# A change to a kernel

A Trainium2 kernel in raw Bass. Each change is traced through the code before it is run; then its result is given, and at the end why.

## The inputs

From the reference program:

~~~python
kernel_name = 'mk_xattn_ffn_d2_seqx_r8_77e9d5'
~~~

The reference program's inputs, by name, type and shape:

~~~text
x: float32 [4, 256, 256]
itok_BxS_13_99985: int32 [4, 256]
ctx_2048: float32 [4, 256, 256]
L0_ffn_weight: bfloat16 [256, 256]
L1_xattn_Wq: float32 [256, 256]
L1_xattn_bq: float32 [256]
L1_xattn_Wkv: float32 [256, 512]
L1_xattn_bkv: float32 [512]
L1_xattn_Wp: float32 [256, 256]
L1_xattn_bp: float32 [256]
L1_ffn_weight: float32 [256, 256]
L1_ffn_bias: float32 [256]
~~~

## The kernel

This version passes the check below. Parts that the changes do not touch are left out, as marked.

~~~python
from contextlib import ExitStack
import concourse.bass as bass
from concourse import mybir
P = 128
F32 = mybir.dt.float32
BF16 = mybir.dt.bfloat16
I16 = mybir.dt.int16
I32 = mybir.dt.int32
ALU = mybir.AluOpType
ACT = mybir.ActivationFunctionType
AX = mybir.AxisListType
EPS = 1e-5
ROUND = 1.5 * 2.0 ** 23
E4M3_MAX = 448.0
E4M3_MIN_NORMAL = 2.0 ** -6
E4M3_ROUND = 1.5 * 2.0 ** 20
LN255 = 5.541263545158426
VOCAB = 12500
FIRST_MAINS = 3
QT_BY_DVE = (5, 7)
KEY_PARTS = (4, 7)
NORM_AT = 4
PARTS = 3
def build(nc, x, tok, ctx_in, w8, wq, bq, wkv, bkv, wp, bp, wt, bt, scratch, out):
    T = x.shape[0] * x.shape[1]
    D = x.shape[2]
    NT = T // P
    NK = ctx_in.shape[0] * ctx_in.shape[1]
    KT = NK // P
    E = ctx_in.shape[0]
    C = D // P
    H = 16
    HD = D // H
    NP = H // 2
    PER = VOCAB // E
    SCALE = 1.0 / HD ** 0.5
    assert (T, D, NK, E) == (1024, 256, 1024, 4)
    x_v = x.rearrange("b s d -> (b s) d").rearrange("(p t) d -> p t d", t=NT)
    out_rows = out.rearrange("b s d -> (b s) d")
    sorted_v = scratch.rearrange("(t p) d -> p t d", p=P)
    tok_v = tok.rearrange("b s -> (b s)").rearrange("(p t) -> p t", t=NT)
    ctx_v = ctx_in.rearrange("e r d -> (e r) d").rearrange("(r p) d -> p r d", p=P)
    with ExitStack() as st:
        def sb(name, shape, dt=F32):
            return st.enter_context(nc.sbuf_tensor(name, shape, dt))
        def sem(name):
            return st.enter_context(nc.semaphore(name))
        xs = sb("xs", [P, NT, D])
        hs = sb("hs", [P, NT, D])
        tokens = sb("tokens", [P, NT], I32)
        tri = sb("tri", [P, P])
        colsum = sb("colsum", [E * NT, P])
        ranks = sb("ranks", [P, E, NT])
        dest_f = sb("dest_f", [P, NT])
        dest = sb("dest", [P, NT], I32)
        starts = sb("starts", [P, E])
        rowid_i = sb("rowid_i", [P, 2, NT], I32)
        rowid = sb("rowid", [P, 2, NT])
        expert = sb("expert", [P, 2, NT])
        is_main = sb("is_main", [P, NT])
        not_main = sb("not_main", [P, NT])
        extra = sb("extra", [P, E - 1, NT])
        clamped = sb("clamped", [P, E - 1])
        tile_expert = sb("tile_expert", [P, NT], I32)
        start_tile = sb("start_tile", [P, E - 1], I32)
        extra_h = sb("extra_h", [P, E - 1, D])
        extra_mask = sb("extra_mask", [P, E - 1])
        token_of = sb("token_of", [P, NT], I32)
        ge = sb("ge", [P, E - 1, NT])
        mask = sb("mask", [P, E, NT])
        ctx = sb("ctx", [P, KT, D])
        ctxT = sb("ctxT", [P, C, NK])
        wkv_s = sb("wkv_s", [P, C, 2 * D])
        wq_s = sb("wq_s", [P, C, D])
        wp_s = sb("wp_s", [P, C, D])
        w8_s = sb("w8_s", [P, C, D], BF16)
        wt_s = sb("wt_s", [P, C, D])
        bkv_b = sb("bkv_b", [P, 2 * D])
        bq_b = sb("bq_b", [P, D])
        bp_b = sb("bp_b", [P, D])
        bt_b = sb("bt_b", [P, D])
        identf = sb("identf", [P, P])
        identb = sb("identb", [P, P], BF16)
        onesf = sb("onesf", [P, P])
        ln255 = sb("ln255", [P, 1])
        warm = sb("warm", [P, 2])
        half = sb("half", [P, NT])
        kv = sb("kv", [P, KT, 2 * D])
        kmax = sb("kmax", [P, KT, H])
        kscale = sb("kscale", [P, KT, H])
        kinv = sb("kinv", [P, KT, H])
        kq = sb("kq", [P, KT, H, HD])
        krest = sb("krest", [P, KT, H, HD])
        ksplit = sb("ksplit", [P, KT * H, 4, HD], BF16)
        keysT = sb("keysT", [P, H, NK], BF16)
        vmax = sb("vmax", [P, D])
        vmaxT = sb("vmaxT", [P, C])
        vscT = sb("vscT", [P, C])
        vinvT = sb("vinvT", [P, C])
        vdiag = sb("vdiag", [P, C, P])
        vinv = sb("vinv", [P, D])
        vq = sb("vq", [P, KT, D])
        vals = sb("vals", [P, KT, D], BF16)
        wamax = sb("wamax", [P, 1])
        w1 = sb("w1", [1, 2])
        w8scale = sb("w8scale", [P, 1])
        w8inv = sb("w8inv", [P, 1])
        w8t = sb("w8t", [P, C * D])
        w8e = sb("w8e", [P, C * D])
        w8q = sb("w8q", [P, C, D], BF16)
        w8T = sb("w8T", [P, C, D], BF16)
        thr = sb("thr", [P, C])
        nthr = sb("nthr", [P, C])
        wlow = sb("wlow", [P, C, D])
        wtern = sb("wtern", [P, C, D])
        wtT = sb("wtT", [P, C, D])
        stats = sb("stats", [P, NT, 6])
        mv = sb("mv", [P, NT, 2])
        vareps = sb("vareps", [P, NT])
        rstd = sb("rstd", [P, NT])
        nmr = sb("nmr", [P, NT])
        hT = sb("hT", [P, 2, 2 * C, P])
        zz = sb("zz", [P, 2, D])
        sig = sb("sig", [P, 2, D])
        gu = sb("gu", [P, 2, D])
        guT = sb("guT", [P, 2, C, P])
        hmax = sb("hmax", [P, NT])
        hmax1 = sb("hmax1", [P, 1])
        h1 = sb("h1", [1, 2])
        hscale = sb("hscale", [P, 1])
        hinv = sb("hinv", [P, 1])
        sab = sb("sab", [P, 1])
        G = 2
        NG = NT // G
        fe = sb("fe", [P, 2, G * D])
        h8 = sb("h8", [P, 2, G * D], BF16)
        h8T = sb("h8T", [P, 2, G * C, P], BF16)
        o8 = sb("o8", [P, 2, G * D], BF16)
        record = ksplit[:, :, :, :].rearrange("p a s d -> p (a s d)").bitcast(F32)[:, 0:NT * (D + 1)].rearrange(
            "p (t d) -> p t d", d=D + 1)
        qraw = kq
        qmax = sb("qmax", [P, NT, H])
        qscale = sb("qscale", [P, NT, H])
        qinv = sb("qinv", [P, NT, H])
        qint = ksplit[:, :, :, :].rearrange("p (t h) s d -> p t h (s d)", h=H)
        qT = kv[:, :, :].bitcast(BF16).rearrange("p t (j q) -> p t j q", q=P)
        nmax = sb("nmax", [P, 4])
        ebias = sb("ebias", [P, 4])
        qcur = sb("qcur", [P, H])
        prob = sb("prob", [P, 2, NK], I16)
        probT = sb("probT", [P, 2, KT, P], BF16)
        lsum = sb("lsum", [P, NT, H])
        linv = sb("linv", [P, H])
        att = krest[:, :, :, :].rearrange("p t h d -> p t (h d)")
        attT = sb("attT", [P, 2, 2 * C, P])
        x4 = vq
        ps = st.enter_context(nc.psum_tensor("ps", [P, 8, 512], F32))
        TRB = [4, 5]
        KVB = [6, 7, 2, 3]
        NS = 3
        T_all = ps[:, 6, :].bitcast(BF16)
        PV = ps[:, 7, 0:D]
        ld_ctx = [sem("ld_ctx0"), sem("ld_ctx1")]
        ld_x, ld_tok, ld_wkv, ld_bkv = sem("ld_x"), sem("ld_tok"), sem("ld_wkv"), sem("ld_bkv")
        ld_w8, ld_wt, ld_wq, ld_wp, ld_b = sem("ld_w8"), sem("ld_wt"), sem("ld_wq"), sem("ld_wp"), sem("ld_b")
        scattered, ld_sorted, ld_order = sem("scattered"), sem("ld_sorted"), sem("ld_order")
        stored = sem("stored")
        consts, idents = sem("consts"), sem("idents")
        dve_done, act_done, pool_done = sem("dve_done"), sem("act_done"), sem("pool_done")
        mask_ready, colsum_full, colsum_ready = sem("mask_ready"), sem("colsum_full"), sem("colsum_ready")
        ranks_full, dest_ready, rowid_ready = sem("ranks_full"), sem("dest_ready"), sem("rowid_ready")
        sched_ready, extra_ready = sem("sched_ready"), sem("extra_ready")
        ctxT_full, ctxT_by_dve, ctxT_by_act = sem("ctxT_full"), sem("ctxT_by_dve"), sem("ctxT_by_act")
        kv_full, kv_ready = sem("kv_full"), sem("kv_ready")
        wide_full, wide_used = sem("wide_full"), sem("wide_used")
        w_ready = sem("w_ready")
        sums1_ready, rstd_ready, h_ready = sem("sums1_ready"), sem("rstd_ready"), sem("h_ready")
        sums2_ready, rstd2, h2_ready = sem("sums2_ready"), sem("rstd2"), sem("h2_ready")
        sums3_ready, rstd3, h3_ready = sem("sums3_ready"), sem("rstd3"), sem("h3_ready")
        sums4_ready, rstd4, h4_ready = sem("sums4_ready"), sem("rstd4"), sem("h4_ready")
        hT_full, hT_ready, z_full = sem("hT_full"), sem("hT_ready"), sem("z_full")
        sig_ready, gu_ready, guT_full, guT_ready = sem("sig_ready"), sem("gu_ready"), sem("guT_full"), sem("guT_ready")
        y_full, y_added = sem("y_full"), sem("y_added")
        kround, kd_ready, krest1 = sem("kround"), sem("kd_ready"), sem("krest1")
        khi, kmid, klo = sem("khi"), sem("kmid"), sem("klo")
        keysT_full, keysT_even, keysT_odd = sem("keysT_full"), sem("keysT_even"), sem("keysT_odd")
        vmax_ready, vdiag_ready, vn_ready, vals_ready = sem("vmax_ready"), sem("vdiag_ready"), sem("vn_ready"), sem("vals_ready")
        scaled_wp = sem("scaled_wp")
        hmax_ready, hinv_ready, hdiv_ready = sem("hmax_ready"), sem("hinv_ready"), sem("hdiv_ready")
        h8_ready, h8T_full, h8T_ready = sem("h8_ready"), sem("h8T_full"), sem("h8T_ready")
        o8_full, o8_ready, x2_ready = sem("o8_full"), sem("o8_ready"), sem("x2_ready")
        h3T_full, h3T_ready, q_full, qraw_ready = sem("h3T_full"), sem("h3T_ready"), sem("q_full"), sem("qraw_ready")
        qinv_ready, qint_ready, qcopy_ready = sem("qinv_ready"), sem("qint_ready"), sem("qcopy_ready")
        qT_full, qT_by_act, qT_by_dve = sem("qT_full"), sem("qT_by_act"), sem("qT_by_dve")
        s_full, max_ready, scaled_max, bias_ready = sem("s_full"), sem("max_ready"), sem("scaled_max"), sem("bias_ready")
        exp_done, t_full, pv_done = sem("exp_done"), sem("t_full"), sem("pv_done")
        probT_by_dve, probT_by_act = sem("probT_by_dve"), sem("probT_by_act")
        qcur_ready, linv_ready, att_ready, x3b_ready = sem("qcur_ready"), sem("linv_ready"), sem("att_ready"), sem("x3b_ready")
        attT_full, attT_ready, proj_full = sem("attT_full"), sem("attT_ready"), sem("proj_full")
        h4T_full, h4T_ready, tern_full, x4_ready = sem("h4T_full"), sem("h4T_ready"), sem("tern_full"), sem("x4_ready")
        def dve_moves(u):
            return u % 2 == 0
        DM = sum(dve_moves(u) for u in range(H))
        AM = H - DM
        def moved(eng, t, u):
            if dve_moves(u):
                eng.wait_ge(probT_by_dve, t * DM + sum(dve_moves(i) for i in range(u + 1)))
            else:
                eng.wait_ge(probT_by_act, t * AM + sum(not dve_moves(i) for i in range(u + 1)))
        def before(t, u, d=1):
            return (t, u - d) if u >= d else (t - 1, u - d + H)
        def count(t, u):
            return t * H + (u + 1)
        def first_tile(t):
            return isinstance(t, int) and t == 0
        def score_buffer(k, u):
            return (k * H + u) % NS
        def score_banks(k, u):
            first = 2 * score_buffer(k, u)
            return ps[:, first:first + 2, :].rearrange("p a n -> p (a n)")
        def tiles(engine, body):
            assert (NT - 2) % NS == 0
            body(0, 0)
            with engine.Fori(0, (NT - 2) // NS) as turn:
                for k in range(NS):
                    body(turn * NS + (1 + k), (1 + k) % NS)
            body(NT - 1, (NT - 1) % NS)
        job_list = [("main", t) for t in range(FIRST_MAINS)] + [("extra", e) for e in range(1, E)]
        job_list += [("main", t) for t in range(FIRST_MAINS, NT)]
        JOBS = len(job_list)
        def sums_step(t):
            return FIRST_MAINS + E + 1 + t // 2 if t <= FIRST_MAINS else t + E + 1
        def tiles_at(step):
            return [t for t in range(NT) if sums_step(t) == step]
        def key_bank(j):
            return 2 + j % 4
        TURN_BANKS = [4, 5, 2, 3]
        PRODUCT_BANKS = [0, 1, 6, 7]
        block = st.enter_context(nc.Block())
        @block.sync
        def _(sp):
            for g in range(2):
                sp.dma_start(ctx[:, 4 * g:4 * g + 4, :], ctx_v[:, 4 * g:4 * g + 4, :]).then_inc(ld_ctx[g], 16)
            sp.dma_start(wkv_s[:, :, :], wkv.rearrange("(c p) n -> p c n", p=P)).then_inc(ld_wkv, 16)
            sp.dma_start(w8_s[:, :, :], w8.rearrange("(c p) n -> p c n", p=P)).then_inc(ld_w8, 16)
            sp.dma_start(wt_s[:, :, :], wt.rearrange("(c p) n -> p c n", p=P)).then_inc(ld_wt, 16)
            sp.dma_start(wq_s[:, :, :], wq.rearrange("(c p) n -> p c n", p=P)).then_inc(ld_wq, 16)
            sp.dma_start(wp_s[:, :, :], wp.rearrange("(c p) n -> p c n", p=P)).then_inc(ld_wp, 16)
            for b_s, b in ((bq_b, bq), (bp_b, bp), (bt_b, bt)):
                sp.dma_start(b_s[:, :], b.partition_broadcast(P)).then_inc(ld_b, 16)
            sp.wait_ge(scattered, 16 * NT)
            sp.dma_start(xs[:, :, :], sorted_v[:, :, 0:D]).then_inc(ld_sorted, 16)
            sp.dma_start(token_of[:, :].unsqueeze(2), sorted_v[:, :, D:D + 1].bitcast(I32),
                         allow_slow_non_contiguous=True).then_inc(ld_order, 16)
        @block.gpsimd
        def _(pool):
            n = [0]
            def step(ins):
                n[0] += 1
                ins.then_inc(pool_done, 1)
                pool.wait_ge(pool_done, n[0])
            g = nc.gpsimd
            g.memset(identf[:, :], 0.0).then_inc(consts, 1)
            g.memset(identb[:, :], 0.0).then_inc(consts, 1)
            g.memset(onesf[:, :], 1.0).then_inc(consts, 1)
            g.memset(half[:, :], -0.5).then_inc(consts, 1)
            g.memset(ln255[:, :], LN255).then_inc(consts, 1)
            pool.wait_ge(consts, 5)
            for m in (identf, identb):
                g.affine_select(out=m[:, :], in_=m[:, :], compare_op=ALU.not_equal, fill=1.0, base=0,
                                pattern=[[-1, P]], channel_multiplier=1).then_inc(idents, 1)
            g.affine_select(out=tri[:, :], in_=onesf[:, :], compare_op=ALU.is_gt, fill=0.0, base=0,
                            pattern=[[1, P]], channel_multiplier=-1).then_inc(idents, 1)
            g.iota(record[:, :, D:D + 1].bitcast(I32), [[1, NT]], base=0, channel_multiplier=NT).then_inc(rowid_ready, 1)
            g.iota(rowid_i[:, 0, :], [[P, NT]], base=0, channel_multiplier=1).then_inc(rowid_ready, 1)
            g.iota(rowid_i[:, 1, :], [[P, NT]], base=0, channel_multiplier=0).then_inc(rowid_ready, 1)
            pool.wait_ge(rowid_ready, 3)
            g.tensor_copy(rowid[:, :, :], rowid_i[:, :, :]).then_inc(rowid_ready, 1)
            pool.wait_ge(dest_ready, 1)
            pool.wait_ge(ld_x, 16)
            for t in range(NT):
                g.indirect_dma_start(scratch, bass.IndirectOffsetOnAxis(ap=dest[:, t:t + 1], axis=0),
                                     record[:, t, :], None).then_inc(scattered, 16)
            g.memset(keysT[:, :, :].bitcast(F32), 0.0).then_inc(consts, 1)
            def inverse_root(lo, hi, signal=None):
                step(g.tensor_scalar(vareps[:, lo:hi], mv[:, lo:hi, 1], EPS, None, ALU.add))
                root = g.tensor_tensor(rstd[:, lo:hi], vareps[:, lo:hi], half[:, 0:hi - lo], ALU.pow)
                if signal is None:
                    step(root)
                else:
                    root.then_inc(signal, 1)
            pool.wait_ge(sums1_ready, 1)
            inverse_root(0, NT, rstd_ready)
            pool.wait_ge(h_ready, NT)
            pool.wait_ge(sched_ready, 1)
            for e in range(E - 1):
                b = pool.value_load(start_tile[0:1, e:e + 1], min_val=0, max_val=NT - 1)
                g.tensor_copy(extra_h[:, e, :], hs[:, b, :]).then_inc(extra_ready, 1)
                g.tensor_copy(extra_mask[:, e:e + 1], extra[:, e, b].unsqueeze(1)).then_inc(extra_ready, 1)
            g.memset(ksplit[:, :, PARTS, :], 0.0).then_inc(consts, 1)
            k3 = krest[:, :, :, :].rearrange("p r h d -> p (r h) d")
            pool.wait_ge(kround, 2)
            g.tensor_tensor(krest[:, :, :, :], kq[:, :, :, :],
                            kscale[:, :, :].unsqueeze(3).broadcast_to([P, KT, H, HD]), ALU.mult).then_inc(kd_ready, 1)
            pool.wait_ge(khi, 2)
            g.tensor_tensor(k3, k3, ksplit[:, :, 0, :], ALU.subtract).then_inc(krest1, 1)
            for t in range(NT):
                pool.wait_ge(sums2_ready, t + 1)
                inverse_root(t, t + 1)
                step(g.tensor_tensor(nmr[:, t:t + 1], mv[:, t, 0:1], rstd[:, t:t + 1], ALU.mult))
                g.tensor_scalar(nmr[:, t:t + 1], nmr[:, t:t + 1], -1.0, None, ALU.mult).then_inc(rstd2, 1)
            pool.wait_ge(kmid, 2)
            g.tensor_tensor(ksplit[:, :, 2, :], k3, ksplit[:, :, 1, :], ALU.subtract).then_inc(klo, 1)
            pool.wait_ge(wide_used, 5)
            g.tensor_tensor(vq[:, :, :], kv[:, :, D:2 * D],
                            vinv[:, :].unsqueeze(1).broadcast_to([P, KT, D]), ALU.mult).then_inc(vn_ready, 1)
            for k in range(2):
                pool.wait_ge(sums3_ready, k + 1)
                inverse_root(k * NT // 2, (k + 1) * NT // 2, rstd3)
            def exp_bias(t, u):
                pool.wait_ge(max_ready, count(t, u))
                if not (first_tile(t) and u < 4):
                    pool.wait_ge(exp_done, count(*before(t, u, 4)))
                slot = slice(u % 4, u % 4 + 1)
                g.tensor_tensor(ebias[:, slot], nmax[:, slot], qcur[:, u:u + 1], ALU.mult).then_inc(scaled_max, 1)
                pool.wait_ge(scaled_max, count(t, u))
                g.tensor_tensor(ebias[:, slot], ebias[:, slot], ln255[:, 0:1], ALU.add).then_inc(bias_ready, 1)
            def attention(t, k):
                if not first_tile(t):
                    pool.wait_ge(bias_ready, t * H)
                g.tensor_copy(qcur[:, :], qscale[:, t, :]).then_inc(qcur_ready, 1)
                pool.wait_ge(qcur_ready, t + 1)
                for u in range(H):
                    exp_bias(t, u)
                    if u == H // 2:
                        g.tensor_tensor(xs[:, t, :], xs[:, t, :], bp_b[:, :], ALU.add).then_inc(x3b_ready, 1)
            pool.wait_ge(ld_b, 48)
            pool.wait_ge(qinv_ready, 2)
            tiles(pool, attention)
            def fourth_root(g2):
                pool.wait_ge(sums4_ready, g2 + 1)
                inverse_root(G * g2, G * g2 + G, rstd4)
            def scatter_output(g2):
                pool.wait_ge(x4_ready, g2 + 1)
                for t in range(G * g2, G * g2 + G):
                    g.indirect_dma_start(out_rows, bass.IndirectOffsetOnAxis(ap=token_of[:, t:t + 1], axis=0),
                                         x4[:, t, :], None).then_inc(stored, 16)
            pool.wait_ge(ld_order, 16)
            for g2 in range(NG - 1):
                fourth_root(g2)
            scatter_output(0)
            fourth_root(NG - 1)
            for g2 in range(1, NG):
                scatter_output(g2)
            pool.wait_ge(stored, 16 * NT)
        @block.scalar
        def _(act):
            a = nc.scalar
            act.dma_start(tokens[:, :], tok_v).then_inc(ld_tok, 16)
            act.dma_start(record[:, :, 0:D], x_v).then_inc(ld_x, 16)
            act.dma_start(bkv_b[:, :], bkv.partition_broadcast(P)).then_inc(ld_bkv, 16)
            act.wait_ge(consts, 5)
            a.activation(warm[:, 0:1], half[:, 0:1], ACT.Sigmoid).then_inc(act_done, 1)
            for g in range(2):
                act.wait_ge(ctxT_full, 2 * g + 2)
                a.copy(ctxT[:, 1, 512 * g:512 * g + 512], ps[:, 2 * g + 1, :]).then_inc(ctxT_by_act, 1)
            def copy_hT(j):
                act.wait_ge(hT_full, j + 1)
                if j >= 2:
                    act.wait_ge(z_full, j - 1)
                a.copy(hT[:, j % 2, 0:C, :], ps[:, TRB[0], 0:D].rearrange("p (c q) -> p c q", c=C)).then_inc(hT_ready, 1)
            def copy_guT(j):
                act.wait_ge(guT_full, j + 1)
                if j >= 2:
                    act.wait_ge(y_full, j - 1)
                a.copy(guT[:, j % 2, :, :], ps[:, TRB[1], 0:D].rearrange("p (c q) -> p c q", c=C)).then_inc(guT_ready, 1)
            def second_norm(t):
                act.wait_ge(rstd2, t + 1)
                a.activation(hs[:, t, :], xs[:, t, :], ACT.Identity, bias=nmr[:, t:t + 1],
                             scale=rstd[:, t:t + 1]).then_inc(h2_ready, 1)
            def key_parts(s):
                k3 = krest[:, :, :, :].rearrange("p r h d -> p (r h) d")
                for i, (need, done) in enumerate(((kd_ready, khi), (krest1, kmid))):
                    if s - KEY_PARTS[i] in (0, 1):
                        rows = slice((s - KEY_PARTS[i]) * KT * H // 2, (s - KEY_PARTS[i] + 1) * KT * H // 2)
                        act.wait_ge(need, 1)
                        a.copy(ksplit[:, rows, i, :], k3[:, rows, :]).then_inc(done, 1)
            def copy_keys(j):
                if j == 0:
                    act.wait_ge(consts, 7)
                act.wait_ge(keysT_full, j + 1)
                a.copy(keysT[0:64, 2 * j, :], ps[0:64, key_bank(j), :].bitcast(BF16)).then_inc(keysT_even, 1)
            copy_hT(0)
            for s in range(JOBS + 3):
                if s + 1 < JOBS:
                    copy_hT(s + 1)
                if s < JOBS:
                    act.wait_ge(z_full, s + 1)
                    if s >= 2:
                        act.wait_ge(gu_ready, s - 1)
                    a.activation(sig[:, s % 2, :], ps[:, s % 2, 0:D], ACT.Sigmoid).then_inc(sig_ready, 1)
                if 1 <= s <= JOBS:
                    copy_guT(s - 1)
                key_parts(s)
                for t in tiles_at(s - 1):
                    second_norm(t)
            a.activation(warm[:, 1:2], half[:, 0:1], ACT.Exp).then_inc(act_done, 1)
            act.wait_ge(hinv_ready, 1)
            for g in range(NG):
                hg = hs[:, G * g:G * g + G, :].rearrange("p t d -> p (t d)")
                a.activation(hg, hg, ACT.Copy, scale=hinv[:, 0:1]).then_inc(hdiv_ready, 1)
            for j in range(4):
                copy_keys(j)
            def copy_h8(g):
                act.wait_ge(h8T_full, g + 1)
                if g >= 2:
                    act.wait_ge(o8_full, g - 1)
                a.copy(h8T[:, g % 2, :, :].rearrange("p c q -> p (c q)"),
                       ps[:, 6 + g % 2, :].bitcast(BF16)[:, 0:G * D]).then_inc(h8T_ready, 1)
            def scale_o8(g):
                act.wait_ge(o8_full, g + 1)
                if g >= 2:
                    act.wait_ge(x2_ready, g - 1)
                a.activation(o8[:, g % 2, :], ps[:, g % 2, :], ACT.Copy, scale=sab[:, 0:1]).then_inc(o8_ready, 1)
            copy_h8(0)
            for g in range(NG):
                if g + 1 < NG:
                    copy_h8(g + 1)
                scale_o8(g)
            for j in range(4, NP):
                copy_keys(j)
            def copy_group(g, full, dst, bank, free_after, signal):
                act.wait_ge(full, g + 1)
                if g >= 2:
                    act.wait_ge(free_after, g - 1)
                a.copy(dst[:, g % 2, :, :].rearrange("p c q -> p (c q)"), ps[:, bank, :]).then_inc(signal, 1)
            for g in range(NG):
                copy_group(g, h3T_full, hT, g, q_full, h3T_ready)
            for t in range(NT):
                if t % (NT // 2) == 0:
                    k = t // (NT // 2)
                    rows = slice(k * NT // 2 * H, (k + 1) * NT // 2 * H)
                    act.wait_ge(qint_ready, 1 + k)
                    for i in range(1 + k, PARTS):
                        a.copy(ksplit[:, rows, i, :], ksplit[:, rows, 0, :]).then_inc(qcopy_ready, 1)
                if t not in QT_BY_DVE:
                    act.wait_ge(qT_full, t + 1)
                    a.copy(qT[:, t, :, :].rearrange("p j q -> p (j q)"), ps[:, t, :].bitcast(BF16)).then_inc(qT_by_act, 1)
            def head_exp(t, k, u):
                act.wait_ge(bias_ready, count(t, u))
                if not (first_tile(t) and u < 2):
                    act.wait_ge(t_full, count(*before(t, u, 2)))
                a.activation(prob[:, u % 2, :], score_banks(k, u), ACT.Exp, bias=ebias[:, u % 4:u % 4 + 1],
                             scale=qscale[:, t, u:u + 1], accum_out=lsum[:, t, u:u + 1]).then_inc(exp_done, 1)
            def head_move(t, u):
                if not dve_moves(u):
                    act.wait_ge(t_full, count(t, u))
                    if not (first_tile(t) and u < 2):
                        act.wait_ge(pv_done, count(*before(t, u, 2)))
                    a.copy(probT[:, u % 2, :, :].rearrange("p k q -> p (k q)"),
                           T_all.bitcast(I16)).then_inc(probT_by_act, 1)
            def attention(t, k):
                for u in range(H):
                    head_exp(t, k, u)
                    if not (first_tile(t) and u < 1):
                        head_move(*before(t, u))
            tiles(act, attention)
            def copy_att(g):
                copy_group(g, attT_full, attT, TURN_BANKS[g], proj_full, attT_ready)
            def copy_h4(g):
                copy_group(g, h4T_full, hT, TURN_BANKS[g], tern_full, h4T_ready)
            copy_att(0)
            head_move(NT - 1, H - 1)
            copy_att(1)
            copy_att(2)
            copy_h4(0)
            copy_att(3)
            for g in range(1, NG):
                copy_h4(g)
        @block.vector
        def _(dve):
            v = nc.vector
            n = [0]
            def step(ins):
                n[0] += 1
                ins.then_inc(dve_done, 1)
                dve.wait_ge(dve_done, n[0])
            dve.wait_ge(ld_tok, 16)
            for e in range(1, E):
                last = v.tensor_scalar(ge[:, e - 1, :], tokens[:, :], float(PER * e), None, ALU.is_ge)
            step(last)
            v.tensor_scalar(mask[:, 0, :], ge[:, 0, :], -1.0, 1.0, ALU.mult, ALU.add)
            for e in range(1, E - 1):
                v.tensor_tensor(mask[:, e, :], ge[:, e - 1, :], ge[:, e, :], ALU.subtract)
            v.tensor_copy(mask[:, E - 1, :], ge[:, E - 2, :]).then_inc(mask_ready, 1)
            dve.wait_ge(colsum_full, 1)
            v.tensor_copy(colsum[:, :], ps[0:E * NT, 4, 0:P]).then_inc(colsum_ready, 1)
            dve.wait_ge(ranks_full, 1)
            step(v.tensor_tensor(ranks[:, :, :], ps[:, 5, 0:E * NT].rearrange("p (e t) -> p e t", e=E), mask[:, :, :],
                                 ALU.mult))
            step(v.tensor_reduce(dest_f[:, :], ranks[:, :, :].rearrange("p e t -> p t e"), AX.X, ALU.add))
            v.tensor_copy(dest[:, :], dest_f[:, :]).then_inc(dest_ready, 1)
            step(v.tensor_copy(starts[:, :], ps[:, 5, E * NT:E * NT + E]))
            dve.wait_ge(rowid_ready, 4)
            step(v.tensor_scalar(expert[:, :, :], rowid[:, :, :], starts[:, 1:2], None, ALU.is_ge))
            for e in range(2, E):
                step(v.scalar_tensor_tensor(expert[:, :, :], rowid[:, :, :], starts[:, e:e + 1], expert[:, :, :],
                                            ALU.is_ge, ALU.add))
            v.tensor_tensor(is_main[:, :], expert[:, 0, :], expert[:, 1, :], ALU.is_equal)
            v.tensor_copy(tile_expert[:, :], expert[:, 1, :])
            v.tensor_scalar(clamped[:, :], starts[:, 1:E], float(T - 1), None, ALU.min)
            step(v.tensor_tensor(not_main[:, :], expert[:, 0, :], expert[:, 1, :], ALU.not_equal))
            step(v.tensor_copy(start_tile[:, :], clamped[:, :]))
            for e in range(1, E):
                v.scalar_tensor_tensor(extra[:, e - 1, :], expert[:, 0, :], float(e), not_main[:, :],
                                       ALU.is_equal, ALU.mult)
            v.tensor_scalar(start_tile[:, :], start_tile[:, :], P.bit_length() - 1, None,
                            ALU.arith_shift_right).then_inc(sched_ready, 1)
            for g in range(2):
# ... lines 520 to 522 left out
            def wide_wait():
                wide_uses[0] += 1
                dve.wait_ge(wide_full, wide_uses[0])
            def wide_free(ins):
                ins.then_inc(wide_used, 1)
                dve.wait_ge(wide_used, wide_uses[0])
            def fp8_round(t, e, q, signal):
                step(v.tensor_scalar(e.bitcast(I32), t.bitcast(I32), 0x7F800000, None, ALU.bitwise_and))
                step(v.tensor_scalar(e, e, E4M3_MIN_NORMAL, E4M3_ROUND, ALU.max, ALU.mult))
                step(v.tensor_tensor(t, t, e, ALU.add))
                v.tensor_tensor(q, t, e, ALU.subtract).then_inc(signal, 1)
            def weights(r):
# ... lines 535 to 538 left out
                if r == 1:
                    wide_wait()
                    wide_free(v.tensor_reduce(w1[:, 0:1], ps[0:1, 5, 0:P], AX.X, ALU.max))
                    v.tensor_scalar(w1[:, 1:2], w1[:, 0:1], 1.0 / E4M3_MAX, 1e-12, ALU.mult, ALU.max).then_inc(w_ready, 1)
                if r == 3:
                    wide_wait()
                    wide_free(v.tensor_copy(w8scale[:, :], ps[:, 5, 0:1]))
                    step(v.reciprocal(w8inv[:, :], w8scale[:, :]))
                    step(v.tensor_scalar(w8t[:, :], w8_s[:, :, :].rearrange("p c n -> p (c n)"), w8inv[:, 0:1], None, ALU.mult))
                    fp8_round(w8t[:, :], w8e[:, :], w8q[:, :, :].rearrange("p c n -> p (c n)"), w_ready)
                if r == KT - 1:
# ... lines 550 to 552 left out
            def first_norm_sums():
                dve.wait_ge(ld_sorted, 16)
                for t in range(NT):
                    v.bn_stats(stats[:, t, :], xs[:, t, :]).then_inc(dve_done, 1)
                n[0] += NT
                dve.wait_ge(dve_done, n[0])
                for t in range(NT):
                    last = v.bn_aggr(mv[:, t, :], stats[:, t, :])
                last.then_inc(sums1_ready, 1)
            dve.wait_ge(ld_bkv, 16)
# ... lines 563 to 571 left out
            for t in range(NT):
                v.tensor_scalar(hs[:, t, :], xs[:, t, :], mv[:, t, 0:1], rstd[:, t:t + 1],
                                ALU.subtract, ALU.mult).then_inc(h_ready, 1)
            def background(s):
                if s == 0:
                    step(v.tensor_reduce(kmax[:, :, :], kk, AX.X, ALU.max, apply_absolute_value=True))
                    step(v.tensor_scalar(kscale[:, :, :], kmax[:, :, :], 1.0 / 127.0, 1e-8, ALU.mult, ALU.max))
                    step(v.reciprocal(kinv[:, :, :], kscale[:, :, :]))
                if s in (1, 2):
                    part = slice((s - 1) * KT // 2, s * KT // 2)
                    step(v.tensor_tensor(kq[:, part, :, :], kk[:, part, :, :],
                                         kinv[:, part, :].unsqueeze(3).broadcast_to([P, KT // 2, H, HD]), ALU.mult))
                    k2 = kq[:, part, :, :].rearrange("p r h d -> p (r h d)")
                    v.tensor_scalar(k2, k2, ROUND, ROUND, ALU.add, ALU.subtract).then_inc(kround, 1)
# ... lines 586 to 589 left out
                if s == 6:
                    wide_wait()
                    wide_free(v.tensor_reduce(vmaxT[:, :], ps[:, 7, 0:D].rearrange("p (c q) -> p c q", c=C),
                                              AX.X, ALU.max))
                    step(v.tensor_scalar(vscT[:, :], vmaxT[:, :], 1.0 / 127.0, 1e-8, ALU.mult, ALU.max))
                    step(v.reciprocal(vinvT[:, :], vscT[:, :]))
                    for c in range(C):
                        last = v.tensor_scalar(vdiag[:, c, :], identf[:, :], vinvT[:, c:c + 1], None, ALU.mult)
                    last.then_inc(vdiag_ready, 1)
                if s == 5:
                    dve.wait_ge(ld_wt, 16)
                    step(v.tensor_reduce(thr[:, :], wt_s[:, :, :], AX.X, ALU.add, apply_absolute_value=True))
                    v.tensor_scalar(nthr[:, :], thr[:, :], 1.0 / D, -0.7, ALU.mult, ALU.mult)
                    step(v.tensor_scalar(thr[:, :], thr[:, :], 1.0 / D, 0.7, ALU.mult, ALU.mult))
                    for c in range(C):
                        last = v.tensor_scalar(wlow[:, c, :], wt_s[:, c, :], nthr[:, c:c + 1], None, ALU.is_lt)
                    step(last)
                    for c in range(C):
# ... lines 608 to 613 left out
                if s == 8:
                    dve.wait_ge(ld_wp, 16)
                    for c in range(C):
                        last = v.tensor_scalar(wp_s[:, c, :], wp_s[:, c, :], vscT[:, c:c + 1], None, ALU.mult)
                    last.then_inc(scaled_wp, 1)
                if s == JOBS + 1:
                    wide_wait()
                    wide_free(v.tensor_copy(wtT[:, :, :].rearrange("p c n -> p (c n)"), ps[:, 7, :]))
            def largest_h(t):
                dve.wait_ge(h2_ready, t + 1)
                v.tensor_reduce(hmax[:, t:t + 1], hs[:, t, :], AX.X, ALU.max,
                                apply_absolute_value=True).then_inc(hmax_ready, 1)
            def gate(j):
                z = ps[:, j % 2, 0:D]
                dve.wait_ge(sig_ready, j + 1)
                step(v.tensor_tensor(zz[:, j % 2, :], z, sig[:, j % 2, :], ALU.mult))
                if j >= 2:
                    dve.wait_ge(guT_full, j - 1)
                v.tensor_tensor(gu[:, j % 2, :], z, zz[:, j % 2, :], ALU.mult).then_inc(gu_ready, 1)
            def add_expert(j):
                y = ps[:, 2 + j % 2, 0:D]
                dve.wait_ge(y_full, j + 1)
                kind, which = job_list[j]
                if kind == "extra":
                    dve.wait_ge(extra_ready, 2 * which)
                    row, rows_mask = xs[:, first_tiles[which - 1], :], extra_mask[:, which - 1:which]
                else:
                    row, rows_mask = xs[:, which, :], is_main[:, which:which + 1]
                v.scalar_tensor_tensor(row, y, rows_mask, row, ALU.mult, ALU.add).then_inc(y_added, 1)
                dve.wait_ge(y_added, j + 1)
            def second_sums(t):
                step(v.bn_stats(stats[:, t, :], xs[:, t, :]))
                v.bn_aggr(mv[:, t, :], stats[:, t, :]).then_inc(sums2_ready, 1)
            def copy_keys(j):
                if j == 0:
                    dve.wait_ge(consts, 7)
                dve.wait_ge(keysT_full, j + 1)
                v.tensor_copy(keysT[64:128, 2 * j + 1, :], ps[64:128, key_bank(j), :].bitcast(BF16)).then_inc(keysT_odd, 1)
# ... lines 652 to 668 left out
            wide_free(v.tensor_reduce(h1[:, 0:1], ps[0:1, 7, 0:P], AX.X, ALU.max))
            v.tensor_scalar(h1[:, 1:2], h1[:, 0:1], 1.0 / E4M3_MAX, 1e-12, ALU.mult, ALU.max).then_inc(hmax_ready, 1)
            wide_wait()
            wide_free(v.tensor_copy(hscale[:, :], ps[:, 7, 0:1]))
            v.tensor_tensor(sab[:, :], hscale[:, :], w8scale[:, :], ALU.mult)
            v.reciprocal(hinv[:, :], hscale[:, :]).then_inc(hinv_ready, 1)
            def tokens_of(a, g):
                return a[:, G * g:G * g + G, :].rearrange("p t d -> p (t d)")
            for g0 in range(0, NG, 2):
# ... lines 678 to 681 left out
                stages = (
                    lambda g: v.tensor_scalar(fe[:, g % 2, :].bitcast(I32), tokens_of(hs, g).bitcast(I32),
                                              0x7F800000, None, ALU.bitwise_and),
                    lambda g: v.tensor_scalar(fe[:, g % 2, :], fe[:, g % 2, :], E4M3_MIN_NORMAL, E4M3_ROUND,
                                              ALU.max, ALU.mult),
                    lambda g: v.tensor_tensor(tokens_of(hs, g), tokens_of(hs, g), fe[:, g % 2, :], ALU.add),
                )
# ... lines 689 to 701 left out
            def norm_tiles(lo, hi, signal):
                for t in range(lo, hi):
                    v.tensor_scalar(hs[:, t, :], xs[:, t, :], mv[:, t, 0:1], rstd[:, t:t + 1],
                                    ALU.subtract, ALU.mult).then_inc(signal, 1)
            def group_sums(g):
                for t in range(G * g, G * g + G):
                    v.bn_stats(stats[:, t, :], xs[:, t, :]).then_inc(dve_done, 1)
                n[0] += G
                dve.wait_ge(dve_done, n[0])
                for t in range(G * g, G * g + G):
                    last = v.bn_aggr(mv[:, t, :], stats[:, t, :])
                return last
            for g in range(NG):
# ... lines 715 to 729 left out
            def head_max(t, k, u):
                dve.wait_ge(s_full, count(t, u))
                if not (first_tile(t) and u < 4):
                    dve.wait_ge(bias_ready, count(*before(t, u, 4)))
                v.tensor_reduce(nmax[:, u % 4:u % 4 + 1], score_banks(k, u), AX.X, ALU.max,
                                negate=True).then_inc(max_ready, 1)
            dve.wait_ge(ld_b, 48)
            bq_g = bq_b[:, :].unsqueeze(1).broadcast_to([P, G, D])
            for k in range(2):
# ... lines 739 to 746 left out
                step(v.tensor_reduce(qmax[:, part, :], qraw[:, part, :, :], AX.X, ALU.max, apply_absolute_value=True))
                step(v.tensor_scalar(qscale[:, part, :], qmax[:, part, :], SCALE / 127.0, 1e-8, ALU.mult, ALU.max))
                step(v.reciprocal(qinv[:, part, :], qscale[:, part, :]))
                v.tensor_scalar(qinv[:, part, :], qinv[:, part, :], SCALE, None, ALU.mult).then_inc(qinv_ready, 1)
                dve.wait_ge(qinv_ready, k + 1)
                step(v.tensor_tensor(qraw[:, part, :, :], qraw[:, part, :, :],
                                     qinv[:, part, :].unsqueeze(3).broadcast_to([P, h2, H, HD]), ALU.mult))
                for i in range(1 + k):
                    v.tensor_scalar(ksplit[:, k * h2 * H:(k + 1) * h2 * H, i, :],
# ... lines 756 to 762 left out
            def head_move(t, u):
                if dve_moves(u):
                    dve.wait_ge(t_full, count(t, u))
                    if not (first_tile(t) and u < 2):
                        dve.wait_ge(pv_done, count(*before(t, u, 2)))
                    v.tensor_copy(probT[:, u % 2, :, :].rearrange("p k q -> p (k q)"),
                                  T_all.bitcast(I16)).then_inc(probT_by_dve, 1)
            def invert_sums(t):
                dve.wait_ge(exp_done, count(t, H - 1))
                v.reciprocal(linv[:, :], lsum[:, t, :]).then_inc(linv_ready, 1)
            def divide(t):
                dve.wait_ge(linv_ready, t + 1)
                dve.wait_ge(pv_done, count(t, H - 1))
                v.tensor_tensor(att[:, t, :].rearrange("p (h d) -> p h d", d=HD),
                                PV.rearrange("p (h d) -> p h d", d=HD),
                                linv[:, :].unsqueeze(2).broadcast_to([P, H, HD]), ALU.mult).then_inc(att_ready, 1)
            def attention(t, k):
                for u in range(H):
                    if not (first_tile(t) and u < 2):
                        head_max(t, k, u)
                    if not (first_tile(t) and u < 2):
                        head_move(*before(t, u, 2))
                    if u == 1 and not first_tile(t):
                        invert_sums(t - 1)
                    if u == 2 and not first_tile(t):
                        divide(t - 1)
# ... lines 789 to 793 left out
            def fourth_norm(g):
                dve.wait_ge(rstd4, g + 1)
                norm_tiles(G * g, G * g + G, h4_ready)
                step(v.tensor_tensor(x4[:, G * g:G * g + G, :], xs[:, G * g:G * g + G, :],
                                     bt_b[:, :].unsqueeze(1).broadcast_to([P, G, D]), ALU.add))
            def add_projection(g):
                dve.wait_ge(proj_full, g + 1)
                step(v.tensor_tensor(tokens_of(xs, g), ps[:, PRODUCT_BANKS[g], :], tokens_of(xs, g), ALU.add))
                group_sums(g).then_inc(sums4_ready, 1)
            def add_ternary(g):
                dve.wait_ge(tern_full, g + 1)
                v.tensor_tensor(tokens_of(x4, g), ps[:, PRODUCT_BANKS[g], :], tokens_of(x4, g), ALU.add).then_inc(x4_ready, 1)
# ... lines 806 to 879 left out
            def expert_product(j, bank, lhs, full):
                kind, which = job_list[j]
                e = which if kind == "extra" else tile_experts[which]
                for c in range(C):
                    last = m.matmul(ps[:, bank, 0:D], lhs[:, c, :], ctxT_e[:, c, e, :], start=(c == 0), stop=(c == C - 1))
                last.then_inc(full, 1)
# ... lines 886 to 906 left out
            def keys_pair(j):
                if j == 0:
                    pe.wait_ge(klo, 1)
                    pe.wait_ge(consts, 7)
                    pe.wait_ge(y_added, JOBS)
                    pe.wait_ge(guT_ready, JOBS)
                elif j >= 4:
                    pe.wait_ge(keysT_even, j - 3)
                    pe.wait_ge(keysT_odd, j - 3)
                for r in range(KT):
                    last = m.transpose(ps[:, key_bank(j), :].bitcast(BF16)[:, r * P:(r + 1) * P], k4[:, r, j, :], identb[:, :])
                last.then_inc(keysT_full, 1)
            def expert_gu(j):
                pe.wait_ge(gu_ready, j + 1)
                if j >= 1:
                    pe.wait_ge(guT_ready, j)
                else:
                    pe.wait_ge(wide_used, 3)
                for c in range(C):
                    last = m.transpose(ps[:, TRB[1], c * P:(c + 1) * P], gu[:, j % 2, c * P:(c + 1) * P], identf[:, :])
                last.then_inc(guT_full, 1)
# ... lines 928 to 956 left out
            def h8_turn(g):
                pe.wait_ge(h8_ready, g + 1)
                if g >= 2:
                    pe.wait_ge(h8T_ready, g - 1)
                h8t = ps[:, 6 + g % 2, :].bitcast(BF16)
                for c in range(G * C):
                    last = m.transpose(h8t[:, c * P:(c + 1) * P], h8[:, g % 2, c * P:(c + 1) * P], identb[:, :])
                last.then_inc(h8T_full, 1)
            def h8_product(g):
                pe.wait_ge(h8T_ready, g + 1)
                if g >= 2:
                    pe.wait_ge(o8_ready, g - 1)
                for i in range(G):
                    for c in range(C):
                        last = m.matmul(ps[:, g % 2, i * D:(i + 1) * D], h8T[:, g % 2, i * C + c, :], w8T[:, c, :],
                                        start=(c == 0), stop=(c == C - 1))
                last.then_inc(o8_full, 1)
# ... lines 974 to 981 left out
            def turn_group(g, src, bank, need, full):
                pe.wait_ge(need, G * g + G)
                for t in range(G * g, G * g + G):
                    for c in range(C):
                        k = (t % G) * C + c
                        last = m.transpose(ps[:, bank, k * P:(k + 1) * P], src[:, t, c * P:(c + 1) * P], identf[:, :])
                last.then_inc(full, 1)
            def product_group(g, lhs, w, bank, need, full):
                pe.wait_ge(need, g + 1)
                for i in range(G):
                    for c in range(C):
                        last = m.matmul(ps[:, bank, i * D:(i + 1) * D], lhs[:, g % 2, i * C + c, :], w[:, c, :],
                                        start=(c == 0), stop=(c == C - 1))
                last.then_inc(full, 1)
# ... lines 996 to 1003 left out
            def scores(t, k, u):
                if not (first_tile(t) and u < NS):
                    pe.wait_ge(exp_done, count(*before(t, u, NS)))
                bank = 2 * score_buffer(k, u)
                for b in range(2):
                    last = m.matmul(ps[:, bank + b, :], qT[:, t, u // 2, :], keysT[:, u, 512 * b:512 * b + 512],
                                    start=True, stop=True)
                last.then_inc(s_full, 1)
# ... lines 1012 to 1022 left out
            def turn(t, u):
                pe.wait_ge(exp_done, count(t, u))
                if not (first_tile(t) and u < 1):
                    moved(pe, *before(t, u))
                for k in range(KT):
                    last = m.transpose(T_all[:, k * P:(k + 1) * P], prob[:, u % 2, k * P:(k + 1) * P].bitcast(BF16), identb[:, :])
                last.then_inc(t_full, 1)
            def weigh(t, u):
                moved(pe, t, u)
                if u == 0 and not first_tile(t):
                    pe.wait_ge(att_ready, t)
                for k in range(KT):
                    last = m.matmul(PV[:, u * HD:(u + 1) * HD], probT[:, u % 2, k, :], vals[:, k, u * HD:(u + 1) * HD],
                                    start=(k == 0), stop=(k == KT - 1))
                last.then_inc(pv_done, 1)
# ... lines 1038 to 1050 left out
            def att_turn(g):
                turn_group(g, att, TURN_BANKS[g], att_ready, attT_full)
            def project(g):
                product_group(g, attT, wp_s, PRODUCT_BANKS[g], attT_ready, proj_full)
            def h4_turn(g):
                pe.wait_ge(attT_ready, g + 1)
                turn_group(g, hs, TURN_BANKS[g], h4_ready, h4T_full)
            def ternary(g):
                pe.wait_ge(sums4_ready, g + 1)
                product_group(g, hT, wtT, PRODUCT_BANKS[g], h4T_ready, tern_full)
# ... lines 1061 to 1081 left out
_NAMES = ["x", "itok_BxS_13_99985", "ctx_2048", "L0_ffn_weight", "L1_xattn_Wq", "L1_xattn_bq", "L1_xattn_Wkv",
          "L1_xattn_bkv", "L1_xattn_Wp", "L1_xattn_bp", "L1_ffn_weight", "L1_ffn_bias"]
def kernel(**inputs):
# ... lines 1085 to 1089 left out
    for name in _NAMES:
        a = np.ascontiguousarray(inputs[name])
        arrays[f"in_{name}"] = a
        args.append(nc.dram_tensor(f"in_{name}", a.shape, mybir.dt.from_np(a.dtype), kind="ExternalInput").ap())
    shape = inputs["x"].shape
    out = nc.dram_tensor("out_0", shape, mybir.dt.float32, kind="ExternalOutput").ap()
    scratch = nc.dram_tensor("scratch", (shape[0] * shape[1], shape[2] + 1), mybir.dt.float32, kind="Internal").ap()
# ... lines 1097 to 1100 left out
~~~

## The check

Each version is built for the chip and then run in the instruction-level simulator with its race detector on. The run must end, and the outputs must be finite and agree with the reference within bounds. A version can fail by a data race, a semaphore race, a deadlock, NaN or inf, wrong values, a read of memory that it has not written, or a refusal by the build. The simulator fills memory that was never written with NaN and refuses most reads of bytes that still belong to an earlier tile. The race detector takes semaphore waits and drains, with what follows from them, as order. Queue order serves between TensorE's matmuls and transposes, except in the row-tile case below; on another engine it does not order a compute instruction's write after an earlier compute instruction's read, whatever the distance. It also counts as data races, when nothing orders them, two engines on one PSUM bank and 32-partition quadrant, reads included; two matmuls from different row tiles of one tiling mode into one bank and quadrant; and two Pool instructions in which different Q7 cores both read or both write the same 16 partitions, the cores being counted from each operand's start partition. A wait on an engine's compute instruction covers its earlier compute instructions. Most reads of SBUF or PSUM bytes last written under another tensor's name are refused, padding included.

## Change 1, to the kernel above

~~~diff
--- before.py
+++ after.py
@@ -16,7 +16,7 @@
 E4M3_ROUND = 1.5 * 2.0 ** 20
 LN255 = 5.541263545158426
 VOCAB = 12500
-FIRST_MAINS = 3
+FIRST_MAINS = 4
 QT_BY_DVE = (5, 7)
 KEY_PARTS = (4, 7)
 NORM_AT = 4
~~~

### Trace

1. The diff has one hunk: `FIRST_MAINS` goes from 3 to 4. It touches `job_list`, `sums_step` and, through `tiles_at`, the order in which tiles get their second LayerNorm. Buffers concerned are `hs`, `xs`, `extra_h`, `mv`, `stats`, `rstd`, `nmr`; semaphores are `sums2_ready`, `rstd2`, `h2_ready`, `extra_ready`, `y_added`. No shape or bank changes.

2. Job order. Before: mains 0, 1, 2, extras 1, 2, 3, mains 3 to 7. After: mains 0, 1, 2, 3 at jobs 0 to 3, extras at jobs 4 to 6, mains 4 to 7 at jobs 7 to 10. `JOBS` stays 3+3+5 = 4+3+4 = 11, so `z_full`, `gu_ready` and the final `y_added` totals are unchanged. Job parity still selects the same double buffers.

3. Do the extras find their operands? `add_expert` waits `extra_ready` at 2, 4, 6, and Pool raises two increments per extra. An extra used one job later only gets more time. Each `add_expert` waits `y_added` at j + 1, so repeated additions to one `xs` row remain ordered. The PE side, `expert_hT`, is partly left out and cannot be checked for its choice of source.

4. `sums_step` by hand. Old constants, `t <= 3` in the first arm: t=0,1 give 8; t=2,3 give 9; then t=4 gives 9, t=5 gives 10, t=6 gives 11, t=7 gives 12. Processing order is 0,1,2,3,4,5,6,7.

5. New constants, `t <= 4` in the first arm with 9 + t//2: t=0,1 give 9; t=2,3 give 10; t=4 gives 11. The second arm gives t=5 at 10, t=6 at 11, t=7 at 12. Thus `tiles_at(10)` = [2, 3, 5] and `tiles_at(11)` = [4, 6]. The order becomes 0,1,2,3,5,4,6,7, no longer ascending.

6. Is every row complete before its sums? Extras end at job 6, and t=5 is job 8 with sums at step 10, the same two-step distance as before. Tile 4 is job 7 with sums at 11, later than needed. Row completeness closes on these distances; the call sites in the Vector loop are left out.

7. Does a consumer depend on ascending order? Vector does `v.bn_aggr(mv[:, t, :], stats[:, t, :]).then_inc(sums2_ready, 1)`, a plain count with no tile identity. Pool runs `for t in range(NT): pool.wait_ge(sums2_ready, t + 1)` and then `inverse_root(t, t + 1)`, which reads `mv[:, t, 1]`.

8. Pool trips. t=0 waits 1, met by tile 0. t=3 waits 4, met by tile 3. t=4 waits 5, and the fifth increment is tile 5's aggregate at step 10. Pool then reads `mv[:, 4, 1]`, followed by `mv[:, 4, 0:1]` for `nmr`. Vector writes `mv[:, 4, :]` only at step 11 and raises the count to 6. The wait at 5 covers tile 5 and what came before it, not tile 4's later aggregate.

9. Might something put Vector's write after Pool's read, leaving only stale values? The release would have to pass through `rstd2` and ScalarE's `h2_ready`. Scalar reaches `second_norm(5)` in its s=11 pass and waits `rstd2` at 6; Pool reaches that only after `sums2_ready` is 6, the increment of tile 4's own aggregate. `second_norm(3)` waits only for 4, so even `h2_ready` at 4 precedes no proof of Pool's trip for tile 4. No printed wait between steps 10 and 11 names Pool's fifth `rstd2`. The two accesses to `mv[:, 4, :]` are unordered.

10. What does Pool's early read hold? `mv` was filled by `first_norm_sums`, so the bytes are written and finite; stale mean and variance would give a wrong `hs[:, 4, :]`. That is a consequence of the same fault.

11. Does a cycle come first? Scalar's `second_norm(5)` needs Vector's step 11 sums. In its s=11 pass `copy_guT(10)` comes before `second_norm(5)`, so the last gate transpose is still served. Where Vector calls `largest_h` is left out; a cycle through `h2_ready` cannot be established from the printed lines.

12. Ranking: the unordered Pool read and Vector write of `mv[:, 4, :]` follow from the printed counts and arise around step 10. Stale statistics rank next, and a possible hang depends on unseen lines. The forecast is a data race on `mv`.

Verdict before the run: it fails with a data race (chance of passing: 4 in 100).

### Result

The version failed with a data race.

~~~text
RaceCondition: Single-core race (core 0)
READ(mv) without proper synchronization with prior op WRITE(mv) which is DVE instruction #137, but this READ is only synchronized with DVE instructions through #134.
Prior Instruction I-2176 : DVE BNStatsAggregate wait:S[dve_done]>=49 out=[dt.float32@mv_set+8:[[16, 128], [1, 2]]] in=[dt.float32@stats_set+24:[[48, 128], [1, 6]]]  update:S[sums2_ready]++1
Current Instruction I-223 :  PL TensorScalarPtr wait:S[sums2_ready]>=5 out=[dt.float32@vareps_set+4:[[8, 128], [1, 1]]] in=[dt.float32@mv_set+9:[[16, 128], [2, 1]], 0.00001] op0=AluOpType.add reverse0=False op1=AluOpType.bypass reverse1=False apply_transpose=False is_tensor_scalar_addr=False is_scalar_tensor_tensor=False is_tensor_tensor_scan=False negate_second_output=False  update:S[pool_done]++1
~~~

## Trying a fix

Step 8 found it: Pool instruction I-223 waits `sums2_ready` >= 5 and reads `mv` at element 9, tile 4's variance. DVE #137, I-2176, writes tile 4's `mv+8`; the wait covers only #134. The repair must make `sums_step` ascend again without preceding the extras' additions.

~~~diff
--- before.py
+++ after.py
@@ -230,5 +230,5 @@
         JOBS = len(job_list)
         def sums_step(t):
-            return FIRST_MAINS + E + 1 + t // 2 if t <= FIRST_MAINS else t + E + 1
+            return FIRST_MAINS + E + t // 2 if t < FIRST_MAINS else t + E + 1
         def tiles_at(step):
             return [t for t in range(NT) if sums_step(t) == step]
~~~

Steps become 8, 8, 9, 9, 9, 10, 11, 12, the passing version's schedule, so the fifth `sums2_ready` belongs to tile 4. The new order of jobs stays. The last extra is job 6, now two steps before the first sums, the distance tiles 4 to 7 already have from their own jobs. The remaining risk is the left-out Vector loop, which likely adds before summing, and left-out uses of `FIRST_MAINS`. Chance of passing: 88 in 100.

The patched version passed the check.

The pass confirms that the patch cures the fault: tiles get their second sums in ascending order again, so each count names the tile that Pool reads. The four mains ahead of the extras stay, and no wait is added. It gives up the later steps that the change gave tiles 0 to 4. That Vector adds before it sums was assumed, since its loop is left out; the patched version was not run on a chip.

## Why change 1 failed

The rule comes from the code: a plain semaphore count serves as a tile index only if the producer works through the tiles in the consumer's order. Before the change the two arms of `sums_step` met at step 9, with tile 3 in the first and tile 4 in the second, so the order ascended.

A chip could be harmed as well. The Trainium skill's architecture page says that engines run independently and synchronize only through semaphores, so Pool can take the statistics left by `first_norm_sums`.

The trace in hindsight. The forecast of a data race on `mv` was right. Step 8 decided it, using the order from step 5.

Step 10's stale statistics are a consequence of the same fault; neither a stale value nor a wrong output was shown, since the report names the write as the prior operation and the read only as unordered with it. Step 3 left `expert_hT` open, and step 11 left open a cycle through the `largest_h` calls. The race report settles neither for the failing version; the patched version, which keeps the new job order, passed the check.

To carry over. When a constant changes a piecewise schedule, list the tiles in their new processing order, and check every wait that treats a plain semaphore count as a tile index against that order.
